# A change to a kernel

A Trainium2 kernel in raw Bass. Each change is traced through the code before it is run; then its result is given, and at the end why.

## The inputs

From the reference program:

~~~python
kernel_name = 'mk_adaln_d1_jaxref_r4_863b99'
~~~

The reference program's inputs, by name, type and shape:

~~~text
L0_attn_x: float32 [8, 1024, 256]
L0_attn_wq: float32 [256, 256]
L0_attn_wk_a: float32 [64, 256]
L0_attn_wk_b: float32 [256, 64]
L0_attn_wv_a: float32 [64, 256]
L0_attn_wv_b: float32 [256, 64]
L0_attn_wo: float32 [256, 256]
L0_ffn_wqkv: float32 [2, 256, 1536]
L0_ffn_q_scale: float32 [2, 64]
L0_ffn_k_scale: float32 [2, 64]
L0_ffn_wo: float32 [2, 512, 256]
L0_ffn_ln_g: float32 [2, 256]
L0_ffn_ln_b: float32 [2, 256]
L0_ffn_w1: float32 [2, 256, 1364]
L0_ffn_b1: float32 [2, 1364]
L0_ffn_w2: float32 [2, 682, 256]
L0_ffn_b2: float32 [2, 256]
L0_c: float32 [8, 256]
L0_wmod: float32 [256, 1536]
~~~

## The kernel

This version passes the check below. Parts that the changes do not touch are left out, as marked.

~~~python
from contextlib import ExitStack
import numpy as np
import concourse.bass as bass
from concourse import mybir
ALU = mybir.AluOpType
ACT = mybir.ActivationFunctionType
AX = mybir.AxisListType
F32 = mybir.dt.float32
BF16 = mybir.dt.bfloat16
F32R = mybir.dt.float32r
I32 = mybir.dt.int32
P = 128
B, N, D = 8, 1024, 256
KT = D // P
# ... lines 15 to 26 left out
CT = 4
CH = CT * P
NC = B * N // CH
# ... lines 30 to 44 left out
X_BUFS = NW
class Signal:
    def __init__(self, sem, per=1):
        self.sem, self.per, self.k = sem, per, 0
    def upto(self, n, c=None):
        return n * self.per + (self.per if c is None else c)
# ... lines 51 to 67 left out
        self.sems, self.per = sems, per
    def upto(self, n):
        return n // len(self.sems) * self.per + self.per
def constants():
    f = np.float32
    ident = np.eye(P, dtype=f)
# ... lines 74 to 98 left out
        mod_d = dram("mod_d", [B, 6, D])
        parts_d = dram("parts_d", [2, 2, D, B, N])
        v_d = dram("v_d", [B, N, NH * 2 * HD])
        att_d = dram("att_d", [B, N, D])
        x1_d = dram("x1_d", [B, N, D])
# ... lines 104 to 106 left out
        ident = ctx.enter_context(nc.sbuf_tensor("ident", [P, P], F32))
        ws = window_signals(nc, ctx)
        wh = WindowHead(nc, ctx)
# ... lines 110 to 115 left out
                "wo": first.enter_context(nc.sbuf_tensor("woT", [P, KT, D], F32)),
# ... lines 117 to 129 left out
def rows(x, n):
    flat = x.rearrange("b n c -> (b n) c").rearrange("(q t p) c -> q p t c", p=P, t=CT)
    return flat[bass.ds(n, 1)].rearrange("q p t c -> (q p) t c")
# ... lines 133 to 136 left out
def padded(x, n, unit):
    per = N // unit
    flat = x[bass.ds(n // per, 1), bass.ds((n % per) * unit + 1, unit), :]
    return flat.rearrange("b (t p) c -> p (b t) c", p=P)
def setup(nc, a, ident, w, mod_d, trig_d, hi_d):
    with ExitStack() as ctx:
        def sb(name, shape, dt=F32):
            return ctx.enter_context(nc.sbuf_tensor(name, shape, dt))
# ... lines 145 to 164 left out
        loaded, turned, steps, silu, stored = (sem("set_loaded"), sem("set_turned"), sem("set_steps"),
                                               sem("set_silu"), sem("set_stored"))
        small, modm = sem("set_small"), sem("set_mod")
        n_loads = [0]
        with nc.Block() as block:
            @block.sync
            def _(sp):
                def load(dst, src):
                    sp.dma_start(dst, src).then_inc(loaded, 16)
                    n_loads[0] += 16
# ... lines 175 to 205 left out
            def _(act):
                act.wait_ge(loaded, total)
                nc.scalar.activation(ce[:], cs[:], ACT.Exp, scale=-1.0).then_inc(silu, 1)
# ... lines 209 to 232 left out
            def _(dve):
# ... lines 234 to 268 left out
                link(nc.vector.tensor_copy(w["wo"][:].rearrange("p k n -> p (k n)"), ps[1][:]))
# ... lines 270 to 274 left out
                scale, gate = mods[:, 1:6:3, :], mods[:, 2:6:3, :]
# ... lines 276 to 282 left out
def layer_norm_steps(nc, dve, chain, n, steps, x, stats, mv, ve, rstd, tmp):
# ... lines 284 to 298 left out
LN_INCS = 3 + RSQRT_INCS
def projections(nc, x, ident, w, mod_d, parts_d, v_d):
    with ExitStack() as ctx:
        def sb(name, shape, dt=F32):
            return ctx.enter_context(nc.sbuf_tensor(name, shape, dt))
        def sig(name, per=1):
            return Signal(ctx.enter_context(nc.semaphore("pj_" + name)), per)
        def arrivals(name, per, bufs=2):
            return Arrivals([ctx.enter_context(nc.semaphore(f"pj_{name}{p}")) for p in range(bufs)], per)
        R = 4
        xt = sb("pj_x", [P, R, CT, D])
        mrow = sb("pj_mod", [P, R, 2, D])
        stats, mv = sb("pj_stats", [P, CT, 6]), sb("pj_mv", [P, CT, 2])
        ve, rstd, tmp = sb("pj_ve", [P, CT]), sb("pj_rstd", [P, CT]), sb("pj_tmp", [P, CT])
        xn = sb("pj_xn", [P, 2, CT, D])
        hm = sb("pj_hm", [P, 2, CT, D])
# ... lines 315 to 322 left out
        loaded = arrivals("loaded", 32, R)
        chain = sig("chain", LN_INCS)
        normed = sig("normed")
        modded = sig("modded", 2)
        turned = sig("turned")
# ... lines 328 to 333 left out
        stored = arrivals("stored", 16 * 5)
# ... lines 335 to 351 left out
        def later(n):
            return not isinstance(n, int) or n >= 2
        def again(n):
            return not isinstance(n, int) or n >= 1
        with nc.Block() as block:
            @block.sync
            def _(sp):
                def load(n, p):
                    if not isinstance(n, int):
                        sp.wait_ge(normed.sem, normed.upto(n - R))
                        sp.wait_ge(modded.sem, modded.upto(n - R))
                    sp.dma_start(xt[:, p], rows(x, n)).then_inc(loaded.sems[p], 16)
                    src = mod_d[bass.ds(n // 2, 1), 0:2, :].to_broadcast([P, 2, D])
                    sp.dma_start(mrow[:, p], src).then_inc(loaded.sems[p], 16)
                def store(n, p):
                    sp.wait_ge(lows.sem, lows.upto(n))
                    for qk in range(2):
                        for part in range(2):
                            dst = parts_d[qk, part].rearrange("(m p) b t -> p m b t", p=P)
                            dst = dst[:, :, bass.ds(n // 2, 1), bass.ds((n % 2) * CH, CH)]
                            sp.dma_start(dst.rearrange("p m b t -> p m (b t)"),
                                         parts[:, p, qk, part].bitcast(F32)).then_inc(stored.sems[p], 16)
                    sp.wait_ge(v_ready.sem, v_ready.upto(n))
                    sp.dma_start(rows(v_d, n), vs[:, p].rearrange("p t h c -> p t (h c)")).then_inc(stored.sems[p], 16)
# ... lines 376 to 386 left out
            def _(dve):
                nc.vector.memset(vs[:, :, :, :, HD:2 * HD], 1.0).then_inc(ones.sem, 1)
                def stats_of(n, r, steps):
                    if steps[0] == 0:
                        dve.wait_ge(loaded.sems[r], loaded.upto(n))
                    layer_norm_steps(nc, dve, chain, n, steps, xt[:, r], stats, mv, ve[:], rstd[:], tmp[:])
                def normalize(n, r):
                    dve.wait_ge(chain.sem, chain.upto(n))
                    if later(n):
                        dve.wait_ge(modded.sem, modded.upto(n - 2))
                    for t in range(CT):
                        last = nc.vector.tensor_scalar(xn[:, r % 2, t, :], xt[:, r, t, :], mv[:, t, 0:1],
                                                       rstd[:, t:t + 1], ALU.subtract, ALU.mult)
                    last.then_inc(normed.sem, 1)
# ... lines 401 to 404 left out
                def body(n, r, following=True):
                    if following:
                        stats_of(n + 2, (r + 2) % R, range(0, 6))
                    low(n, r % 2, 0)
                    if following:
                        stats_of(n + 2, (r + 2) % R, range(6, 10))
                    low(n, r % 2, 1)
                    if following:
                        stats_of(n + 2, (r + 2) % R, range(10, LN_INCS))
                        normalize(n + 2, (r + 2) % R)
# ... lines 415 to 419 left out
            def _(pool):
                def modulate(n, r):
                    p = r % 2
                    pool.wait_ge(normed.sem, normed.upto(n))
                    for t_in, t_out, row, op in ((xn, xn, 1, ALU.mult), (xn, hm, 0, ALU.add)):
# ... lines 425 to 428 left out
                        nc.gpsimd.tensor_tensor(t_out[:, p], t_in[:, p],
                                                mrow[:, r, row, :].unsqueeze(1).to_broadcast([P, CT, D]),
                                                op).then_inc(modded.sem, 1)
                def body(n, r, following=True):
                    if following:
                        modulate(n + 2, (r + 2) % R)
# ... lines 435 to 438 left out
            def _(pe):
                def turn(n, p):
                    pe.wait_ge(modded.sem, modded.upto(n))
                    if again(n):
                        pe.wait_ge(h_ready.sem, h_ready.upto(n - 1))
                    for t in range(CT):
                        for k in range(KT):
                            last = nc.tensor.transpose(pH[:, k, t * P:(t + 1) * P],
                                                       hm[:, p, t, k * P:(k + 1) * P], ident[:])
                    last.then_inc(turned.sem, 1)
# ... lines 449 to 482 left out
            def _(act):
                act.wait_ge(ones.sem, 1)
                def h_out(n, p):
                    act.wait_ge(turned.sem, turned.upto(n))
                    if later(n):
                        act.wait_ge(q_done.sem, q_done.upto(n - 2))
                    nc.scalar.copy(hT[:, p], pH[:]).then_inc(h_ready.sem, 1)
                def body(n, p, following=True):
# ... lines 491 to 493 left out
                    nc.scalar.copy(lat[:, p], pL[:, 0, :]).then_inc(lat_ready.sem, 1)
# ... lines 495 to 497 left out
                    nc.scalar.copy(parts[:, p, 0, 0], pQ[:]).then_inc(hi_ready.sem, 1)
                    act.wait_ge(k_done.sem, k_done.upto(n))
                    nc.scalar.copy(parts[:, p, 1, 0], pK[:]).then_inc(hi_ready.sem, 1)
# ... lines 501 to 510 left out
def full_attention(nc, a, ident, parts_d, v_d, att_d, trig_d, wh):
    KB = N // P
    HALF = N // 2
    QB = HALF // P
    PAIRS = GH // 2
    TOP = 64
# ... lines 517 to 525 left out
    with ExitStack() as ctx:
        def sb(name, shape, dt=F32):
            return ctx.enter_context(nc.sbuf_tensor(name, shape, dt))
        def sem(name):
            return ctx.enter_context(nc.semaphore("fa_" + name))
# ... lines 531 to 555 left out
        stored = [Signal(sem(f"stored{half}"), 16) for half in range(2)]
# ... lines 557 to 578 left out
        def drive(eng, body):
            for n in range(GROUPS):
                body(n, n % NB)
        with nc.Block() as block:
            @block.sync
            def _(sp):
                def load(n, s):
# ... lines 586 to 588 left out
                    for stack, qk, order in ((Qs, 0, Q_PARTS), (Ks, 1, K_PARTS)):
                        for slot, part in enumerate(order):
                            src = parts_d[qk, part].rearrange("(g a e d) b t -> e d g a b t", d=HD, e=2, a=PAIRS)
                            for e in range(2):
                                at = e * TOP + slot * HD
# ... lines 594 to 598 left out
                    src = v_d[bass.ds(b, 1), :, bass.ds(g * (GH * 2 * HD), GH * 2 * HD)]
                    sp.dma_start(V[:, s].rearrange("p k h c -> p k (h c)"),
                                 src.rearrange("b (k p) c -> p (b k) c", p=P)).then_inc(v_in.sems[s], 16)
                def max_rows(n, s, half):
                    sp.wait_ge(row_free, max_use(n, half) + 1)
                    for part in range(2):
                        for e in range(2):
                            for a in range(PAIRS):
                                at, col = e * TOP + SROWS + part, (e * PAIRS + a) * QB
                                dst = Qs[at:at + 1, s, a, half * HALF:(half + 1) * HALF].bitcast(F32)
                                src = nrow[col:col + QB, s, half, part, :].bitcast(F32)
                                sp.dma_start(dst, src).then_inc(max_in[half].sems[s], 16)
                def store(n, half):
                    sp.wait_ge(row_free, sums_use(n, half) + 1)
                    b, g = n // NG, n % NG
                    dst = att_d[bass.ds(b, 1), half * HALF:(half + 1) * HALF, bass.ds(g * (GH * HD), GH * HD)]
                    sp.dma_start(dst.rearrange("b (k p) c -> p (b k) c", p=P),
                                 att[:, half]).then_inc(stored[half].sem, 16)
# ... lines 617 to 636 left out
            def _(pool):
                for i in range(wh.PIECES):
                    wh.high(pool, nc.gpsimd.tensor_copy, 0, i)
                    wh.low(pool, 0, i)
            @block.tensor
            def _(pe):
# ... lines 643 to 650 left out
                def row_scores(n, s, j):
# ... lines 652 to 655 left out
                    for e in range(2):
                        at = e * TOP
                        last = nc.tensor.matmul(slot[:, e, :], Qs[at:at + SROWS, s, a, q * P:(q + 1) * P],
                                                Ks[at:at + SROWS, s, a, kh * HALF:(kh + 1) * HALF],
                                                start=True, stop=True)
                    last.then_inc(row_full, 1)
                def turn_max(n, half):
                    pe.wait_ge(neg.sem, neg.upto(n, half + 1))
                    slot = row_slot()
                    nc.tensor.transpose(slot[0:MCOLS, 0, 0:P], nm[:, half, :], ident[:]).then_inc(row_full, 1)
                def scores(n, s, k, a):
# ... lines 667 to 672 left out
                    for e in range(2):
                        at = e * TOP
                        nc.tensor.matmul(pS[:, (s * exped.per + u + e) % T, :],
                                         Ks[at:at + SROWS + 2, s, a, kb * P:(kb + 1) * P],
                                         Qs[at:at + SROWS + 2, s, a, half * HALF:(half + 1) * HALF],
# ... lines 678 to 691 left out
                def turn_sums(n, half):
                    pe.wait_ge(o_out.sem, o_out.upto(n, half + 1))
                    slot = row_slot()
                    for t in range(QB):
                        last = nc.tensor.transpose(slot[:, 0, t * P:(t + 1) * P], OT[:, half, t * P:(t + 1) * P],
                                                   ident[:])
# ... lines 698 to 724 left out
                drive(pe, body)
                sums(GROUPS - 1, (GROUPS - 1) % NB, STEPS - 1)
                turn_sums(GROUPS - 1, 1)
            @block.scalar
            def _(act):
                def copy_out(n, half):
# ... lines 731 to 733 left out
                    nc.scalar.copy(OT[:, half, :], pO[:]).then_inc(o_out.sem, 1)
# ... lines 735 to 747 left out
                drive(act, body)
                copy_out(GROUPS - 1, 1)
            @block.vector
            def _(dve):
# ... lines 752 to 756 left out
                def row_slot():
# ... lines 758 to 760 left out
                    first = base if isinstance(base, int) else 0
# ... lines 762 to 770 left out
                def max_out(n, s, half):
# ... lines 772 to 774 left out
                    nc.vector.tensor_tensor(nrow[:, s, half, 1, :], neg_row, nrow[:, s, half, 0, :].bitcast(F32),
                                            ALU.subtract).then_inc(row_free, 1)
                def divide(n, half):
# ... lines 778 to 783 left out
                    nc.vector.tensor_tensor(dst, r[:, :, 0:HD],
                                            rec[:, half, :].unsqueeze(2).to_broadcast([P, QB * GH, HD]),
                                            ALU.mult).then_inc(row_free, 1)
# ... lines 787 to 794 left out
                    negative(n, 1)
                    for k in range(STEPS):
                        if k == KB and not is_last(n):
                            negative(n + 1, 0)
                        if not is_last(n):
                            row_max(2 * k)
                            row_max(2 * k + 1)
                        if k == 0:
                            max_out(n, s, 1)
                        if k == 2 and not is_first(n):
                            divide(n - 1, 1)
                        if k == KB and not is_last(n):
                            max_out(n + 1, (s + 1) % NB, 0)
                        if k == KB + 2:
                            divide(n, 0)
                drive(dve, body)
                divide(GROUPS - 1, 1)
def attention_out(nc, x, ident, w, mod_d, att_d, x1_d, lo_dst, hi_dst, wh, ws):
    with ExitStack() as ctx:
        def sb(name, shape, dt=F32):
            return ctx.enter_context(nc.sbuf_tensor(name, shape, dt))
        def sig(name, per=1):
            return Signal(ctx.enter_context(nc.semaphore("ao_" + name)), per)
# ... lines 818 to 964 stand in the diff
        def sb(name, shape, dt=F32):
            return ctx.enter_context(nc.sbuf_tensor("wa_" + name, shape, dt))
        def sems(name):
            return [ctx.enter_context(nc.semaphore(f"wa{layer}_{name}")) for layer in range(DEPTH)]
        self.nc = nc
        self.wqkv = sb("wqkv", [P, 2, KT, 3 * INNER], F32R)
        self.wo = sb("wo", [P, 2, INNER // P, D], F32R)
        self.trig = sb("trig", [P, NW, 4, DH])
        self.mask = sb("mask", [P, 2 * WIN])
        self.xs = sb("xs", [P, X_BUFS, 2, P])
        self.xo = sb("xo", [P, X_BUFS, P])
        self.x2 = sb("x2", [P, 2, 2, P])
        self.w_in, self.w_high, self.w_low = sems("w_in"), sems("w_high"), sems("w_low")
    def stage(self, ctx, layer):
        self.qkv_in = ctx.enter_context(self.nc.sbuf_tensor(f"wa{layer}_qkv_in", [P, KT, 3 * INNER], F32))
        self.wo_in = ctx.enter_context(self.nc.sbuf_tensor(f"wa{layer}_wo_in", [P, INNER // P, D], F32))
    def load_weights(self, sp, a, trig_d, layer):
        for dst, src in ((self.qkv_in[:], a["L0_ffn_wqkv"][layer].rearrange("(k p) n -> p k n", p=P)),
                         (self.wo_in[:], a["L0_ffn_wo"][layer].rearrange("(k p) n -> p k n", p=P)),
                         (self.trig[:].rearrange("p w a c -> p w (a c)"),
                          trig_d[layer].rearrange("w p c -> p w c")),
                         (self.mask[:], a["mask"][1])):
            sp.dma_start(dst, src).then_inc(self.w_in[layer], 16)
    def loaded(self, eng, layer):
        eng.wait_ge(self.w_in[layer], 16 * 4)
    def piece(self, i):
# ... lines 991 to 994 left out
        return self.wo_in[:, hp], self.wo[:, 0, hp], self.wo[:, 1, hp]
    def high(self, eng, copy, layer, i):
        raw, high, _ = self.piece(i)
        if i == 0:
            self.loaded(eng, layer)
        copy(high, raw).then_inc(self.w_high[layer], 1)
    def low(self, pool, layer, i):
        raw, high, low = self.piece(i)
        pool.wait_ge(self.w_high[layer], i + 1)
        self.nc.gpsimd.tensor_tensor(low, raw, high.bitcast(F32), ALU.subtract).then_inc(self.w_low[layer], 1)
    def ready(self, eng, layer):
        eng.wait_ge(self.w_low[layer], self.PIECES)
    def load_x(self, sp, s, src, n):
        lo_s, hi_s = src
        r, b, t = n % X_BUFS, n // NW, n % NW
        for dst, rows_ in ((self.xs[:, r, 0, :], lo_s[b, t * P:(t + 1) * P, :]),
                           (self.xs[:, r, 1, :], hi_s[b, t * P:(t + 1) * P, :]),
                           (self.xo[:, r, :], hi_s[b, t * P + 1:(t + 1) * P + 1, :])):
            sp.dma_start(dst, rows_).then_inc(s["x_in"].sems[r], 16)
class FeedForwardHead:
    PIECES = 6
    FULL = (HB - 1) * P
    LAST = P // 2
    def __init__(self, nc, ctx):
        def sb(name, shape, dt=F32):
            return ctx.enter_context(nc.sbuf_tensor("ff_" + name, shape, dt))
        def sems(name):
            return [ctx.enter_context(nc.semaphore(f"ff{layer}_{name}")) for layer in range(DEPTH)]
# ... lines 1023 to 1032 left out
        self.stats, self.mv = sb("stats", [P, CT, 6]), sb("mv", [P, CT, 2])
        self.ve, self.rstd, self.tmp = sb("ve", [P, CT]), sb("rstd", [P, CT]), sb("tmp", [P, CT])
# ... lines 1035 to 1043 left out
    def load_weights(self, sp, a, layer):
        full, last = self.FULL, self.LAST
        sp.wait_ge(self.zeroed[layer], 3)
        w1_rows = a["L0_ffn_w1"][layer].rearrange("(k p) n -> p k n", p=P)
        loads = [
# ... lines 1049 to 1054 left out
            (self.b2[:], a["L0_ffn_b2"][layer:layer + 1, :].to_broadcast([P, D])),
        ]
        with self.nc.allow_non_contiguous_dma(reason="short vectors, once per layer"):
            for half in range(2):
                row = a["L0_ffn_b1"][layer, half * HID:(half + 1) * HID]
                loads.append((self.b1[:, half, 0:HB - 1], row[0:full].rearrange("(k p) -> p k", p=P)))
                loads.append((self.b1[half * last:half * last + HL, half, HB - 1:HB],
                              row[full:HID].rearrange("(p k) -> p k", k=1)))
            loads.append((self.lg[:], a["L0_ffn_ln_g"][layer].rearrange("(k p) -> p k", p=P)))
            loads.append((self.lb[:], a["L0_ffn_ln_b"][layer].rearrange("(k p) -> p k", p=P)))
            for dst, src in loads:
                sp.dma_start(dst, src).then_inc(self.w_in[layer], 16)
    def loaded(self, eng, layer):
        eng.wait_ge(self.w_in[layer], 16 * 13)
# ... lines 1069 to 1074 left out
    def high(self, eng, copy, layer, i):
        raw, high, _ = self.piece(i)
        if i == 0:
            self.loaded(eng, layer)
        copy(high, raw).then_inc(self.w_high[layer], 1)
    def low(self, pool, layer, i):
        raw, high, low = self.piece(i)
        pool.wait_ge(self.w_high[layer], i + 1)
        self.nc.gpsimd.tensor_tensor(low, raw, high.bitcast(F32), ALU.subtract).then_inc(self.w_low[layer], 1)
    def ready(self, eng, layer):
        eng.wait_ge(self.w_low[layer], self.PIECES)
    def load_x(self, sp, s, src, n):
        lo_s, hi_s = src
        p = n % 2
        for dst, rows_ in ((self.hx[:, p, :, 0:P], rows(lo_s, n)), (self.hx[:, p, :, P:D], shifted(hi_s, n, CH)),
                           (self.xo[:, p], padded(hi_s, n, CH))):
            sp.dma_start(dst, rows_).then_inc(s["x_in"].sems[p], 16)
    def norm(self, dve, s, layer, n, steps):
        c, p, at = s["chain"], n % 2, layer * NC + n
        if steps[0] == 0:
            dve.wait_ge(s["x_in"].sems[p], s["x_in"].upto(at))
        layer_norm_steps(self.nc, dve, c, at, [k for k in steps if k < LN_INCS], self.hx[:, p], self.stats, self.mv,
                         self.ve[:], self.rstd[:], self.tmp[:])
        if steps[-1] == LN_INCS:
            dve.wait_ge(c.sem, c.upto(at))
            if n >= 2:
                dve.wait_ge(s["turned"].sem, s["turned"].upto(at - 2))
            for t in range(CT):
                last = self.nc.vector.tensor_scalar(self.hn[:, p, t, :], self.hx[:, p, t, :], self.mv[:, t, 0:1],
                                                    self.rstd[:, t:t + 1], ALU.subtract, ALU.mult)
            last.then_inc(s["normed"].sem, 1)
def window_signals(nc, ctx):
    pairs = HEADS // 2
    per = dict(
        x_turned=1, x_high=1, xT_ready=1,
        qk_done=2, v_done=1, v_ready=1,
        squared=2, chain=4, newton=POOL_RSQRT_INCS, scaled=1, rotated=4,
# ... lines 1112 to 1114 left out
        projected=1, added=1,
    )
    signals = {name: Signal(ctx.enter_context(nc.semaphore("wa_" + name)), k) for name, k in per.items()}
    for name, bufs, k in (("x_in", X_BUFS, 48), ("stored", 2, 32)):
        signals[name] = Arrivals([ctx.enter_context(nc.semaphore(f"wa_{name}{p}")) for p in range(bufs)], k)
    return signals
def window_attention(nc, a, layer, ident, src, dst, wh, s, fh, fs):
    TILES = B * NW
    PAIRS = HEADS // 2
    R = WIN_BUFS
# ... lines 1125 to 1127 left out
    with ExitStack() as ctx:
        def sb(name, shape, dt=F32):
            return ctx.enter_context(nc.sbuf_tensor(f"wa{layer}_{name}", shape, dt))
        def pb(name, shape):
            return ctx.enter_context(nc.psum_tensor(f"wa{layer}_{name}", shape, F32))
        fh.stage(ctx, layer)
        wqkv, wo, trig, mask, xs, xo, x2 = wh.wqkv, wh.wo, wh.trig, wh.mask, wh.xs, wh.xo, wh.x2
# ... lines 1135 to 1149 left out
        pT = sb("pT", [P, 2, 2, 2, P])
        oT = sb("oT", [P, 2, PAIRS, P], F32R)
        gate = sb("gate", [P, PAIRS])
        pQK, pV, pM = pb("pQK", [P, 2, INNER]), pb("pV", [P, INNER]), pb("pM", [P, 512])
        pS, pP, pO = pb("pS", [P, 2, 512]), pb("pP", [P, 512]), pb("pO", [P, PAIRS, P])
        pX, pY = pM[:, 0:D], pM[:, D:2 * D]
# ... lines 1156 to 1171 left out
        def drive(eng, body):
            for i in range(TILES + 3):
                body(i, i % NW)
        with nc.Block() as block:
            @block.sync
            def _(sp):
                def store(n, p):
                    sp.wait_ge(s["added"].sem, s["added"].upto(g(n)))
                    b, t = n // NW, n % NW
                    flat = lo_t[bass.ds(b, 1), bass.ds(t * P, P), :].rearrange("b p c -> (b p) c")
                    sp.dma_start(flat, x2[:, p, 0, :]).then_inc(s["stored"].sems[p], 16)
                    flat = hi_t[bass.ds(b, 1), bass.ds(t * P + 1, P), :].rearrange("b p c -> (b p) c")
                    sp.dma_start(flat, x2[:, p, 1, :]).then_inc(s["stored"].sems[p], 16)
# ... lines 1185 to 1187 left out
                        sp.wait_ge(fs["stored"].sems[0], fs["stored"].upto(base // CT - 2))
                        sp.wait_ge(fs["stored"].sems[1], fs["stored"].upto(base // CT - 1))
# ... lines 1190 to 1194 left out
                        sp.wait_ge(s["stored"].sems[0], s["stored"].upto(g(2 * CT - 2)))
                        sp.wait_ge(s["stored"].sems[1], s["stored"].upto(g(2 * CT - 1)))
# ... lines 1197 to 1199 left out
            def _(pe):
# ... lines 1201 to 1207 left out
                def project(n, j):
# ... lines 1209 to 1238 left out
                def scores(n, w, grp):
# ... lines 1240 to 1245 left out
                    for hp in (2 * grp, 2 * grp + 1):
                        for hh in range(2):
                            at = hh * DH
# ... lines 1249 to 1253 left out
                def turn_p(n, w, hp):
# ... lines 1255 to 1257 left out
                    for hh in range(2):
                        for side in sides(w):
                            at = (hh * 2 + side) * P
# ... lines 1261 to 1275 left out
                def project_out(n):
# ... lines 1277 to 1281 left out
                    last.then_inc(s["projected"].sem, 1)
# ... lines 1283 to 1316 left out
            def _(act):
                def x_out(n):
# ... lines 1319 to 1321 left out
                    nc.scalar.copy(xT[:, 0].rearrange("p k t -> p (k t)"), pX).then_inc(s["x_high"].sem, 1)
                def square(n, j):
                    act.wait_ge(s["qk_done"].sem, s["qk_done"].upto(g(n), j + 1))
                    if not early(n, 1):
                        act.wait_ge(s["chain"].sem, s["chain"].upto(g(n - 1), j + 1))
                    nc.scalar.activation(sq[:, j * INNER:(j + 1) * INNER], pQK[:, j, :],
                                         ACT.Square).then_inc(s["squared"].sem, 1)
                def v_out(n, r):
# ... lines 1330 to 1332 left out
                    nc.scalar.copy(V[:, r].rearrange("p h c -> p (h c)"), pV[:]).then_inc(s["v_ready"].sem, 1)
                def q_out(n, p):
# ... lines 1335 to 1337 left out
                    nc.scalar.copy(qT[:, p].rearrange("p a t -> p (a t)"), pM[:]).then_inc(s["q_ready"].sem, 1)
# ... lines 1339 to 1344 left out
                def exponentials(n, w, hp):
# ... lines 1346 to 1349 left out
                    for hh in range(2):
                        h = 2 * hp + hh
                        last = nc.scalar.activation(pr[:, hp % 2, hh, lo:], sm[:, hp % 2, hh, lo:], ACT.Exp,
                                                    bias=mn[:, p, h:h + 1], scale=-1.0,
# ... lines 1354 to 1366 left out
                        act.wait_ge(s["projected"].sem, s["projected"].upto(g(n - 1)))
# ... lines 1368 to 1401 left out
            def _(pool):
                def weigh(n, w, hp):
                    p, lo = w % 2, first_key(w)
                    pool.wait_ge(s["inverse"].sem, s["inverse"].upto(g(n), hp + 1))
                    if not fresh(n, hp):
                        pool.wait_ge(s["p_turned"].sem, g(n) * PAIRS + hp - 1)
                    inv = ri[:, p, 2 * hp:2 * hp + 2].unsqueeze(2).to_broadcast([P, 2, 2 * WIN - lo])
                    nc.gpsimd.tensor_tensor(pn[:, hp % 2, :, lo:], pr[:, hp % 2, :, lo:], inv,
                                            ALU.mult).then_inc(s["weighted"].sem, 1)
                def newton(n):
                    c = s["newton"]
                    pool.wait_ge(s["chain"].sem, s["chain"].upto(g(n)))
# ... lines 1414 to 1421 left out
                def body(i, w):
                    if within(i - 2):
                        for hp in range(PAIRS):
                            weigh(i - 2, (w - 2) % NW, hp)
                    if within(i):
                        newton(i)
                    if 0 <= i - SPLIT_AT < fh.PIECES:
                        fh.low(pool, layer, i - SPLIT_AT)
                drive(pool, body)
            @block.vector
            def _(dve):
# ... lines 1433 to 1477 left out
                def scale(n):
# ... lines 1479 to 1483 left out
                def rotate(n, w, step):
                    c = s["rotated"]
                    hd = DH // 2
                    if step < 2:
                        at, other = step * hd, hd - step * hd
# ... lines 1489 to 1502 left out
                def add(n, r):
                    dve.wait_ge(s["projected"].sem, s["projected"].upto(g(n)))
                    dve.wait_ge(s["x_in"].sems[r], s["x_in"].upto(g(n)))
                    if not early(n, 2):
                        dve.wait_ge(s["stored"].sems[r % 2], s["stored"].upto(g(n - 2)))
                    nc.vector.tensor_tensor(x2[:, r % 2, 0, :], pY[:, 0:P], xs[:, r, 0, :], ALU.add)
                    nc.vector.tensor_tensor(x2[:, r % 2, 1, :], pY[:, P:D], xo[:, r, :],
                                            ALU.add).then_inc(s["added"].sem, 1)
# ... lines 1511 to 1547 left out
def ffn_signals(nc, ctx):
    per = dict(
        chain=LN_INCS, normed=1, biased=2, turned=1, hT_ready=2 * KT, h_split=1,
        gated=HB, lifted=HB - 1, gelu=HB, mixed=HB, u_high=HB, u_split=HB, y_done=1, summed=1, scaled=1, final=1,
# ... lines 1552 to 1556 left out
def feed_forward(nc, a, layer, ident, src, dst, x1_d, mod_d, trig_d, out, wh, ws, fh, s):
# ... lines 1558 to 1560 left out
    with ExitStack() as ctx:
        def sb(name, shape, dt=F32):
            return ctx.enter_context(nc.sbuf_tensor(f"ff{layer}_{name}", shape, dt))
# ... lines 1564 to 1574 left out
            x1 = sb("x1", [P, 2, CT, D])
# ... lines 1576 to 1581 left out
        pY = ctx.enter_context(nc.psum_tensor(f"ff{layer}_pY", [P, CT, D], F32))
        LAST = fh.LAST
# ... lines 1584 to 1588 left out
        def drive(body):
            for n in range(NC):
                body(n, n % 2)
# ... lines 1592 to 1594 left out
                def load(n):
                    sp.wait_ge(s["normed"].sem, s["normed"].upto(g(n - 2)))
                    sp.wait_ge(s["biased"].sem, s["biased"].upto(g(n - 2)))
                    fh.load_x(sp, s, src, n)
# ... lines 1599 to 1609 left out
                                         yo[:, p, 2 * half:2 * half + 2]).then_inc(s["stored"].sems[p], 16)
                    else:
                        sp.wait_ge(s["summed"].sem, s["summed"].upto(g(n)))
                        sp.dma_start(rows(dst[0], n), y[:, p, :, 0:P]).then_inc(s["stored"].sems[p], 16)
                        sp.dma_start(padded(dst[1], n, CH), y[:, p, :, P:D]).then_inc(s["stored"].sems[p], 16)
# ... lines 1615 to 1618 left out
                sp.wait_ge(ws["stored"].sems[0], ws["stored"].upto(tiles - 2))
                sp.wait_ge(ws["stored"].sems[1], ws["stored"].upto(tiles - 1))
# ... lines 1621 to 1625 left out
                            sp.wait_ge(s["stored"].sems[chunk], s["stored"].upto(g(chunk)))
# ... lines 1627 to 1634 left out
                    sp.wait_ge(s["stored"].sems[0], s["stored"].upto(g(NC - 2)))
                    sp.wait_ge(s["stored"].sems[1], s["stored"].upto(g(NC - 1)))
# ... lines 1637 to 1651 left out
                        dve.wait_ge(s["gated"].sem, s["gated"].upto(g(n - 2)))
# ... lines 1653 to 1661 left out
                            dve.wait_ge(s["stored"].sems[p], s["stored"].upto(g(n - 2)))
                    nc.vector.tensor_tensor(y[:, p], pY[:], xb[:, p], ALU.add).then_inc(s["summed"].sem, 1)
                NORM_PARTS = (range(0, 6), range(6, 12), range(12, LN_INCS + 1))
                def body(n, p, following=True):
                    for j in range(HB):
                        mix(n, j)
                        if following and j < len(NORM_PARTS):
                            fh.norm(dve, s, layer, n + 1, NORM_PARTS[j])
                    if following:
                        split_h(n + 1, 1 - p)
                    finish(n, p)
# ... lines 1673 to 1705 left out
                            pool.wait_ge(s["stored"].sems[p], s["stored"].upto(g(n - 2)))
# ... lines 1707 to 1713 left out
                def turn(n, p):
                    pe.wait_ge(s["normed"].sem, s["normed"].upto(g(n)))
                    if not early(n, 1):
                        pe.wait_ge(s["hT_ready"].sem, s["hT_ready"].upto(g(n - 1)))
                    for t in range(CT):
                        for k in range(KT):
                            last = nc.tensor.transpose(pH[:, k, t * P:(t + 1) * P],
                                                       hn[:, p, t, k * P:(k + 1) * P], ident[:])
                    last.then_inc(s["turned"].sem, 1)
# ... lines 1723 to 1762 left out
                    act.wait_ge(s["turned"].sem, s["turned"].upto(g(n)))
# ... lines 1764 to 1766 left out
                        act.wait_ge(s["gated"].sem, s["gated"].upto(g(n - 2)))
# ... lines 1768 to 1772 left out
                    act.wait_ge(s["gated"].sem, s["gated"].upto(g(n), j + 1))
# ... lines 1774 to 1784 left out
                def body(n, p, following=True):
                    gelu(n, 0)
                    for j in range(1, HB):
                        gelu(n, j)
                        u_high(n, j - 1)
                    u_high(n, HB - 1)
                    if following:
                        h_out(n + 1, 1 - p)
# ... lines 1793 to 1815 left out
~~~

## The check

Each version is built for the chip and then run in the instruction-level simulator with its race detector on. The run must end, and the outputs must be finite and agree with the reference within bounds. A version can fail by a data race, a semaphore race, a deadlock, NaN or inf, wrong values, a read of memory that it has not written, or a refusal by the build. The simulator fills memory that was never written with NaN and refuses most reads of bytes that still belong to an earlier tile. The race detector takes semaphore waits and drains, with what follows from them, as order. Queue order serves between TensorE's matmuls and transposes, except in the row-tile case below; on another engine it does not order a compute instruction's write after an earlier compute instruction's read, whatever the distance. It also counts as data races, when nothing orders them, two engines on one PSUM bank and 32-partition quadrant, reads included; two matmuls from different row tiles of one tiling mode into one bank and quadrant; and two Pool instructions in which different Q7 cores both read or both write the same 16 partitions, the cores being counted from each operand's start partition. A wait on an engine's compute instruction covers its earlier compute instructions. Most reads of SBUF or PSUM bytes last written under another tensor's name are refused, padding included.

## Change 1, to the kernel above

~~~diff
--- before.py
+++ after.py
@@ -818,147 +818,186 @@
         def arrivals(name, per, bufs=2):
             return Arrivals([ctx.enter_context(nc.semaphore(f"ao_{name}{p}")) for p in range(bufs)], per)
         R = 4
+        NP = NC // 2
+        RB = 3
         at = sb("ao_att", [P, R, CT, D])
         xt = sb("ao_x", [P, R, CT, D])
-        mrow = sb("ao_mod", [P, R, 3, D])
-        aT = sb("ao_aT", [P, KT, CH])
+        mrow = sb("ao_mod", [P, RB, 3, D])
+        wg = sb("ao_wg", [P, 2, KT, D])
+        aT = sb("ao_aT", [P, 2, KT, CH])
         x1 = sb("ao_x1", [P, R, CT, D])
-        stats, mv = sb("ao_stats", [P, CT, 6]), sb("ao_mv", [P, CT, 2])
-        ve, rstd, tmp = sb("ao_ve", [P, CT]), sb("ao_rstd", [P, CT]), sb("ao_tmp", [P, CT])
+        stats, mv = sb("ao_stats", [P, 2 * CT, 6]), sb("ao_mv", [P, 2, 2 * CT, 2])
+        ve, tmp = sb("ao_ve", [P, 2 * CT]), sb("ao_tmp", [P, 2 * CT])
+        rstd, shift = sb("ao_rstd", [P, 2, 2 * CT]), sb("ao_shift", [P, 2, 2 * CT])
         xn = sb("ao_xn", [P, 2, CT, D])
         hm = sb("ao_hm", [P, 2, CT, D])
-        pT = ctx.enter_context(nc.psum_tensor("ao_pT", [P, KT, CH], F32))
-        pY = ctx.enter_context(nc.psum_tensor("ao_pY", [P, CT, D], F32))
-        loaded = arrivals("loaded", 48, R)
+        pT = ctx.enter_context(nc.psum_tensor("ao_pT", [P, 2, KT, CH], F32))
+        pY = ctx.enter_context(nc.psum_tensor("ao_pY", [P, 2, CT, D], F32))
+        rows_in = arrivals("rows_in", 16, RB)
+        loaded = arrivals("loaded", 32, R)
         turned, aT_ready, projected = sig("turned"), sig("aT_ready"), sig("projected")
-        gated = sig("gated", 2)
+        weighed, gated = sig("weighed"), sig("gated")
         chain = sig("chain", LN_INCS)
+        offset = sig("offset")
         normed = sig("normed")
         modded = sig("modded", 2)
-        stored = arrivals("stored", 48, R)
-        def later(n):
-            return not isinstance(n, int) or n >= 2
-        def again(n):
-            return not isinstance(n, int) or n >= 1
-        def drive(eng, body):
-            for n in range(R):
-                body(n, n)
-            with eng.Fori(1, NC // R) as i:
-                for r in range(R):
-                    body(i * R + r, r)
+        kept = arrivals("kept", 16, R)
+        stored = arrivals("stored", 32)
         with nc.Block() as block:
             @block.sync
             def _(sp):
-                def load(n, p):
-                    if not isinstance(n, int):
-                        sp.wait_ge(modded.sem, modded.upto(n - R))
-                    sp.dma_start(at[:, p], rows(att_d, n)).then_inc(loaded.sems[p], 16)
-                    sp.dma_start(xt[:, p], rows(x, n)).then_inc(loaded.sems[p], 16)
-                    src = mod_d[bass.ds(n // 2, 1), 2:5, :].to_broadcast([P, 3, D])
-                    sp.dma_start(mrow[:, p], src).then_inc(loaded.sems[p], 16)
-                def store(n, r):
+                def load_rows(b):
+                    if b >= RB:
+                        sp.wait_ge(modded.sem, modded.upto(2 * (b - RB) + 1))
+                    sp.dma_start(mrow[:, b % RB], mod_d[b:b + 1, 2:5, :].to_broadcast([P, 3, D])
+                                 ).then_inc(rows_in.sems[b % RB], 16)
+                def load(n):
+                    if n >= R:
+                        sp.wait_ge(turned.sem, turned.upto(n - R))
+                        sp.wait_ge(gated.sem, gated.upto(n - R))
+                    sp.dma_start(at[:, n % R], rows(att_d, n)).then_inc(loaded.sems[n % R], 16)
+                    sp.dma_start(xt[:, n % R], rows(x, n)).then_inc(loaded.sems[n % R], 16)
+                def store_sum(n):
                     sp.wait_ge(gated.sem, gated.upto(n))
-                    sp.dma_start(rows(x1_d, n), x1[:, r]).then_inc(stored.sems[r], 16)
+                    sp.dma_start(rows(x1_d, n), x1[:, n % R]).then_inc(kept.sems[n % R], 16)
+                def store(n):
                     sp.wait_ge(modded.sem, modded.upto(n))
-                    sp.dma_start(rows(lo_dst, n), hm[:, r % 2, :, 0:P]).then_inc(stored.sems[r], 16)
-                    sp.dma_start(padded(hi_dst, n, CH), hm[:, r % 2, :, P:D]).then_inc(stored.sems[r], 16)
-                for n in range(R):
-                    load(n, n)
-                with sp.Fori(0, NC // R - 1) as i:
-                    for r in range(R):
-                        store(i * R + r, r)
-                        load(i * R + R + r, r)
-                for i, n in enumerate(range(NC - R, NC)):
-                    for tile in range(i * X_BUFS // R, (i + 1) * X_BUFS // R):
-                        sp.wait_ge(stored.sems[tile // CT], stored.upto(tile // CT))
-                        wh.load_x(sp, ws, (lo_dst, hi_dst), tile)
-                    store(n, n % R)
+                    sp.dma_start(rows(lo_dst, n), hm[:, n % 2, :, 0:P]).then_inc(stored.sems[n % 2], 16)
+                    sp.dma_start(padded(hi_dst, n, CH), hm[:, n % 2, :, P:D]).then_inc(stored.sems[n % 2], 16)
+                    if n % 2 == 1 and n // 2 + RB < B:
+                        load_rows(n // 2 + RB)
+                load(0)
+                load_rows(0)
+                load(1)
+                load(2)
+                load(3)
+                load_rows(1)
+                load_rows(2)
+                for n in range(NC + 2):
+                    if n + R < NC:
+                        load(n + R)
+                    if n < NC:
+                        store_sum(n)
+                    if n >= NC - 2:
+                        chunk = n - NC + 2
+                        for tile in range(chunk * X_BUFS // 4, (chunk + 1) * X_BUFS // 4):
+                            sp.wait_ge(stored.sems[tile // CT], stored.upto(tile // CT))
+                            wh.load_x(sp, ws, (lo_dst, hi_dst), tile)
+                    if n >= 2:
+                        store(n - 2)
+                for p in range(2):
+                    sp.wait_ge(stored.sems[p], stored.upto(NC - 2 + p))
                 for n in range(NC - R, NC):
-                    sp.wait_ge(stored.sems[n % R], stored.upto(n))
+                    sp.wait_ge(kept.sems[n % R], kept.upto(n))
             @block.tensor
             def _(pe):
-                def body(n, r):
-                    pe.wait_ge(loaded.sems[r], loaded.upto(n))
-                    if again(n):
-                        pe.wait_ge(aT_ready.sem, aT_ready.upto(n - 1))
+                def turn(n):
+                    pe.wait_ge(loaded.sems[n % R], loaded.upto(n))
+                    if n >= 2:
+                        pe.wait_ge(aT_ready.sem, aT_ready.upto(n - 2))
                     for t in range(CT):
                         for k in range(KT):
-                            last = nc.tensor.transpose(pT[:, k, t * P:(t + 1) * P],
-                                                       at[:, r, t, k * P:(k + 1) * P], ident[:])
+                            last = nc.tensor.transpose(pT[:, n % 2, k, t * P:(t + 1) * P],
+                                                       at[:, n % R, t, k * P:(k + 1) * P], ident[:])
                     last.then_inc(turned.sem, 1)
+                def project(n):
                     pe.wait_ge(aT_ready.sem, aT_ready.upto(n))
-                    if again(n):
-                        pe.wait_ge(gated.sem, gated.upto(n - 1, 1))
+                    pe.wait_ge(weighed.sem, weighed.upto(n // 2))
+                    if n >= 2:
+                        pe.wait_ge(gated.sem, gated.upto(n - 2))
                     for t in range(CT):
                         for k in range(KT):
-                            last = nc.tensor.matmul(pY[:, t, :], aT[:, k, t * P:(t + 1) * P], w["wo"][:, k, :],
-                                                    start=(k == 0), stop=(k == KT - 1))
+                            last = nc.tensor.matmul(pY[:, n % 2, t, :], aT[:, n % 2, k, t * P:(t + 1) * P],
+                                                    wg[:, n // 2 % 2, k, :], start=(k == 0), stop=(k == KT - 1))
                     last.then_inc(projected.sem, 1)
-                drive(pe, body)
+                turn(0)
+                for n in range(NC):
+                    if n + 1 < NC:
+                        turn(n + 1)
+                    project(n)
             @block.scalar
             def _(act):
-                def body(n, r):
+                def a_out(n):
                     act.wait_ge(turned.sem, turned.upto(n))
-                    if again(n):
-                        act.wait_ge(projected.sem, projected.upto(n - 1))
-                    nc.scalar.copy(aT[:], pT[:]).then_inc(aT_ready.sem, 1)
-                drive(act, body)
+                    if n >= 2:
+                        act.wait_ge(projected.sem, projected.upto(n - 2))
+                    nc.scalar.copy(aT[:, n % 2], pT[:, n % 2]).then_inc(aT_ready.sem, 1)
+                def normalize(n):
+                    b = n // 2
+                    act.wait_ge(offset.sem, offset.upto(b))
+                    if n >= 2:
+                        act.wait_ge(modded.sem, modded.upto(n - 2))
+                    for t in range(CT):
+                        at_ = n % 2 * CT + t
+                        last = nc.scalar.activation(xn[:, n % 2, t, :], x1[:, n % R, t, :], ACT.Identity,
+                                                    bias=shift[:, b % 2, at_:at_ + 1],
+                                                    scale=rstd[:, b % 2, at_:at_ + 1])
+                    last.then_inc(normed.sem, 1)
+                for n in range(NC + R):
+                    if n < NC:
+                        a_out(n)
+                    if n >= R:
+                        normalize(n - R)
             @block.vector
             def _(dve):
-                def gate(n, r):
-                    dve.wait_ge(loaded.sems[r], loaded.upto(n))
+                def weigh(b):
+                    dve.wait_ge(rows_in.sems[b % RB], rows_in.upto(b))
+                    if b >= 2:
+                        dve.wait_ge(projected.sem, projected.upto(2 * b - 3))
+                    nc.vector.tensor_tensor(wg[:, b % 2], w["wo"][:],
+                                            mrow[:, b % RB, 0, :].unsqueeze(1).to_broadcast([P, KT, D]),
+                                            ALU.mult).then_inc(weighed.sem, 1)
+                def add(n):
+                    dve.wait_ge(loaded.sems[n % R], loaded.upto(n))
                     dve.wait_ge(projected.sem, projected.upto(n))
-                    if not (isinstance(n, int) and n < R):
-                        dve.wait_ge(stored.sems[r], stored.upto(n - R))
-                    row = mrow[:, r, 0, :].unsqueeze(1).to_broadcast([P, CT, D])
-                    nc.vector.tensor_tensor(x1[:, r], pY[:], row, ALU.mult).then_inc(gated.sem, 1)
-                def add(n, r):
-                    dve.wait_ge(gated.sem, gated.upto(n, 1))
-                    nc.vector.tensor_tensor(x1[:, r], x1[:, r], xt[:, r], ALU.add).then_inc(gated.sem, 1)
-                def stats_of(n, r, steps):
+                    if n >= R:
+                        dve.wait_ge(kept.sems[n % R], kept.upto(n - R))
+                        dve.wait_ge(normed.sem, normed.upto(n - R))
+                    nc.vector.tensor_tensor(x1[:, n % R], pY[:, n % 2], xt[:, n % R], ALU.add).then_inc(gated.sem, 1)
+                def stats_of(b, steps):
+                    r = 2 * b % R
                     if steps[0] == 0:
-                        dve.wait_ge(gated.sem, gated.upto(n))
-                    layer_norm_steps(nc, dve, chain, n, steps, x1[:, r], stats, mv, ve[:], rstd[:], tmp[:])
-                def normalize(n, r):
-                    dve.wait_ge(chain.sem, chain.upto(n))
-                    if later(n):
-                        dve.wait_ge(modded.sem, modded.upto(n - 2))
-                    for t in range(CT):
-                        last = nc.vector.tensor_scalar(xn[:, r % 2, t, :], x1[:, r, t, :], mv[:, t, 0:1],
-                                                       rstd[:, t:t + 1], ALU.subtract, ALU.mult)
-                    last.then_inc(normed.sem, 1)
-                def body(n, r, following=True):
-                    stats_of(n, r, range(0, 6))
-                    if following:
-                        gate(n + 1, (r + 1) % R)
-                    stats_of(n, r, range(6, 8))
-                    if following:
-                        add(n + 1, (r + 1) % R)
-                    stats_of(n, r, range(8, LN_INCS))
-                    normalize(n, r)
-                gate(0, 0)
-                add(0, 0)
-                for n in range(R):
-                    body(n, n)
-                with dve.Fori(1, NC // R - 1) as i:
-                    for r in range(R):
-                        body(i * R + r, r)
-                for n in range(NC - R, NC):
-                    body(n, n % R, following=n + 1 < NC)
-            @block.gpsimd
-            def _(pool):
-                def body(n, r):
-                    p = r % 2
-                    pool.wait_ge(normed.sem, normed.upto(n))
-                    for t_in, t_out, row, op in ((xn, xn, 2, ALU.mult), (xn, hm, 1, ALU.add)):
-                        if row == 1:
-                            pool.wait_ge(modded.sem, modded.upto(n, 1))
-                            if later(n):
-                                pool.wait_ge(stored.sems[(r - 2) % R], stored.upto(n - 2))
-                        nc.gpsimd.tensor_tensor(t_out[:, p], t_in[:, p],
-                                                mrow[:, r, row, :].unsqueeze(1).to_broadcast([P, CT, D]),
-                                                op).then_inc(modded.sem, 1)
-                drive(pool, body)
+                        dve.wait_ge(gated.sem, gated.upto(2 * b + 1))
+                    layer_norm_steps(nc, dve, chain, b, steps, x1[:, r:r + 2].rearrange("p r t c -> p (r t) c"), stats,
+                                     mv[:, b % 2], ve[:], rstd[:, b % 2], tmp[:])
+                def offsets(b):
+                    dve.wait_ge(chain.sem, chain.upto(b))
+                    nc.vector.scalar_tensor_tensor(out=shift[:, b % 2], in0=mv[:, b % 2, :, 0], scalar=-1.0,
+                                                   in1=rstd[:, b % 2], op0=ALU.mult,
+                                                   op1=ALU.mult).then_inc(offset.sem, 1)
+                def modulate(n):
+                    row = mrow[:, n // 2 % RB]
+                    dve.wait_ge(normed.sem, normed.upto(n))
+                    nc.vector.tensor_tensor(xn[:, n % 2], xn[:, n % 2],
+                                            row[:, 2, :].unsqueeze(1).to_broadcast([P, CT, D]),
+                                            ALU.mult).then_inc(modded.sem, 1)
+                    dve.wait_ge(modded.sem, modded.upto(n, 1))
+                    if n >= 2:
+                        dve.wait_ge(stored.sems[n % 2], stored.upto(n - 2))
+                    nc.vector.tensor_tensor(hm[:, n % 2], xn[:, n % 2],
+                                            row[:, 1, :].unsqueeze(1).to_broadcast([P, CT, D]),
+                                            ALU.add).then_inc(modded.sem, 1)
+                weigh(0)
+                add(0)
+                add(1)
+                for b in range(NP):
+                    more = b + 1 < NP
+                    if more:
+                        weigh(b + 1)
+                    stats_of(b, range(0, 2))
+                    if more:
+                        add(2 * b + 2)
+                    if b > 0:
+                        modulate(2 * b - 2)
+                    stats_of(b, range(2, 6))
+                    if more:
+                        add(2 * b + 3)
+                    stats_of(b, range(6, LN_INCS))
+                    offsets(b)
+                    if b > 0:
+                        modulate(2 * b - 1)
+                modulate(NC - 2)
+                modulate(NC - 1)
 class WindowHead:
     PIECES = 6
     def __init__(self, nc, ctx):
~~~

### Trace

1. The diff has one hunk, the body of `attention_out`.
 - Constants: `NP`, `RB = 3`.
 - SBUF: `mrow` shrinks to 3 slots per batch; `wg` is new; `aT` gets 2 slots; `stats`, `mv`, `ve`, `rstd`, `tmp` widen to 8 columns; `shift` is new.
 - PSUM: `pT` and `pY` get 2 slots each.
 - Semaphores: `rows_in` (3×16), `loaded` (4×32), `weighed`, `gated` (now 1 per chunk), `offset`, `kept` (4×16), `stored` (2×32).
 - SP: `load_rows`, `load`, `store_sum`, `store`, unrolled over 18 trips.
 - PE: `turn` one chunk ahead of `project`, which uses `wg`.
 - ACT: `a_out`, and normalization by `Identity`, four chunks late.
 - DVE: `weigh`, `add`, paired statistics, `offsets`, `modulate`. The Pool block goes.

2. Sizes. `NC` = 8·1024/512 = 16 and `NP` = 8. `mrow` falls from 12 to 9 KiB, `wg` adds 4 KiB, `aT` adds 4 KiB, and the small tensors add well under 1 KiB. Growth is about 5 KiB and the resident total is not printed. `pT` is 2·2·512·4 = 8 KiB and `pY` is 2·4·256·4 = 8 KiB, so all 8 banks are used exactly. `window_attention` allocates its own PSUM set, including `pQK`, `pS` and `pO`, under its own `ExitStack`; no PSUM tensor is seen to live across phases.

3. PSUM sharing. Each slot of `pT` is two whole banks, and so is each slot of `pY`. `turn(n)` waits `aT_ready.upto(n - 2)`, so PE writes the slot ACT has finished. `project(n)` waits `gated.upto(n - 2)`, so the DVE read of that slot is over. In a `pY` bank two 256-column groups follow each other, k=0 then k=1 for each t. The Trainium skill's PSUM page says a first matmul clears the bank's bits and not its data; the earlier group is complete by then.

4. Does folding the gate into the weights keep the values? Output columns are scaled by row 2 of `mod_d`, and `wg[p,k,c] = wo·gate[c]` scales the same columns. Chunks 2b and 2b+1 belong to batch b, matched by `wg[:, n // 2 % 2]`. `weigh(b)` rewrites slot b%2 after `projected.upto(2*b - 3)`, the last chunk of batch b-2. `project(n)` waits `weighed.upto(n // 2)`. This closes.

5. `mrow` reuse. `load_rows(3)` is issued in `store(1)` and waits `modded.upto(1)` = 4. The modulations of chunks 0 and 1 have read slot 0 by then, and `weigh(0)`, earlier on DVE, is covered. `load_rows(7)` comes from `store(9)`; `store(11)` would ask for 8 and is stopped by `< B`. `weigh(b)` waits on `rows_in` before any read of the slot.

6. Inputs and `x1`. `load(4)` waits for turned 1 and gated 1, so both readers of slot 0 are done. `add(4)` waits `kept` 16 on slot 0 and `normed.upto(0)`. Do the statistics of batch 0, also a DVE read, precede that write? `normalize(0)` waits `offset.upto(0)`, and `offsets(0)` waits `chain.upto(0)`, so the chain is finished through ACT. This does not lean on DVE queue order.

7. Small tensors at batch b+2. `offsets(b)` reads `mv` and `rstd`; ACT reads `rstd` and `shift` up to chunk 2b+1. In iteration b+1 DVE ends with `modulate(2b+1)`, which waits `normed.upto(2b+1)`. All those reads are over before batch b+2 touches the slot. `stats`, `ve` and `tmp` have one slot; `offsets(b)` waits for the full chain before batch b+1 writes them.

8. `xn` and `hm`. `normalize(n)` waits for both modulations of n-2. The in-place multiply is followed by a wait on `modded.upto(n, 1)` before the add. `hm` slot n%2 is rewritten after `stored.upto(n - 2)`, and `store(n)` waits for both modulations.

9. Deadlock, first trips. SP at n=0 issues `load(4)` after gated 1, from `add(0)`. DVE in b=0 needs projected 4 for `add(3)`; PE runs `turn(4)` before `project(3)`, needing only `load(4)` and `aT_ready` 3. `offsets(0)` follows. In b=1, `add(4)` needs `normed` 1. ACT reaches `normalize(0)` after `a_out(4)`, which needs projected 3. `project(4)` follows `turn(5)`, needing `load(5)` at SP n=1, free after gated 2. This moves.

10. Deadlock, general trip b. `add(2b+3)` needs `turn(2b+4)`, hence `load(2b+4)` at the start of SP trip 2b. SP has first passed `store(2b-3)`, which needs `modulate(2b-3)`, done at the end of b-1. `weigh(b+1)` needs `load_rows(b+1)`, issued at the end of trip 2b-1 after that same store. `modulate(2b-2)` needs `store(2b-4)` in trip 2b-2, reachable after gated 2b-1. No cycle.

11. Last trips. In b=7 no `add` runs; `modulate(12)` waits for `normalize(12)`, which needs `offset` 7, already given. After the loop `modulate(14)` waits for `normalize(14)`, freed by `offset` 8 and modded chunk 12. SP trips 16 and 17 store 14 and 15. No engine is left waiting.

12. The window loads. `X_BUFS = NW`, and a batch of 1024 rows in tiles of 128 gives 8. Trips 14 to 17 take tiles 0–1, 2–3, 4–5, 6–7. `tile // CT` is 0 or 1, valid for two semaphores, and `upto` gives 32. Could store 2 meet the wait for store 0? `store(2)` needs `modulate(2)`, which itself waits for 32 on that semaphore. Tile 4 reads padded row 512 from chunk 0, already waited for. Closing waits on `stored` and `kept` cover all stores.

13. Operands. `scalar_tensor_tensor` gives (−mean)·rstd on [P, 8]; `activation` takes [P, 1] scale and bias, which the Trainium skill's ScalarE page allows, so the result is (x−mean)·rstd. Both DVE SBUF inputs start at partition 0.

14. Does `layer_norm_steps` handle eight row tiles? Its body is left out. It receives `x`, `stats` and `mv` with 8 on the tile axis; a hard count of `CT` inside would leave half unwritten. The printed lines do not decide this, so no fault can be laid there.

15. Weighing. No printed line yields a race, cycle or wrong value. The riskiest new access is the overwrite of `x1` by `add(n)`, closed by `normed.upto(n - R)` with `kept.upto(n - R)`. What remains is the unseen norm helper and the SBUF total. The forecast is a pass.

Verdict before the run: it passes the check (chance of passing: 80 in 100).

### Result

The version passed the check. It also gave the right result on a Trainium2 chip.

## Why change 1 passed

A near version deadlocked:

~~~text
DeadlockException: Deadlock detected!
simulate(): machine quiescent with 5 timeline(s) still parked — deadlock:
  Core 0: DVE waits for SP, SP waits for DVE.
  The program has branches, so an instruction said to be still to come may never run.
  Core 0: DVE is stuck at I-20580 (EventSemaphore, just before kernel.py:938): ao_rows_in0 (Sem194) is 16 and must be >= 32. SP I-19885 (DMACopy, kernel.py:850) would add 16, but comes 8 instructions after I-19873, where SP is stuck; 2 more instructions would add to it.
[cut]
~~~

From that version to this one (the hunks that bear on the fault; 2 others are left out):

~~~diff
--- before.py
+++ after.py
@@ -820,7 +820,8 @@
         R = 4
         NP = NC // 2
+        RB = 3
         at = sb("ao_att", [P, R, CT, D])
         xt = sb("ao_x", [P, R, CT, D])
-        mrow = sb("ao_mod", [P, 2, 3, D])
+        mrow = sb("ao_mod", [P, RB, 3, D])
         wg = sb("ao_wg", [P, 2, KT, D])
         aT = sb("ao_aT", [P, 2, KT, CH])
@@ -833,5 +834,5 @@
         pT = ctx.enter_context(nc.psum_tensor("ao_pT", [P, 2, KT, CH], F32))
         pY = ctx.enter_context(nc.psum_tensor("ao_pY", [P, 2, CT, D], F32))
-        rows_in = arrivals("rows_in", 16)
+        rows_in = arrivals("rows_in", 16, RB)
         loaded = arrivals("loaded", 32, R)
         turned, aT_ready, projected = sig("turned"), sig("aT_ready"), sig("projected")
@@ -841,13 +842,14 @@
         normed = sig("normed")
         modded = sig("modded", 2)
-        stored = arrivals("stored", 48, R)
+        kept = arrivals("kept", 16, R)
+        stored = arrivals("stored", 32)
         with nc.Block() as block:
             @block.sync
             def _(sp):
                 def load_rows(b):
-                    if b >= 2:
-                        sp.wait_ge(modded.sem, modded.upto(2 * b - 3))
-                    sp.dma_start(mrow[:, b % 2], mod_d[b:b + 1, 2:5, :].to_broadcast([P, 3, D])
-                                 ).then_inc(rows_in.sems[b % 2], 16)
+                    if b >= RB:
+                        sp.wait_ge(modded.sem, modded.upto(2 * (b - RB) + 1))
+                    sp.dma_start(mrow[:, b % RB], mod_d[b:b + 1, 2:5, :].to_broadcast([P, 3, D])
+                                 ).then_inc(rows_in.sems[b % RB], 16)
                 def load(n):
                     if n >= R:
@@ -856,11 +858,13 @@
                     sp.dma_start(at[:, n % R], rows(att_d, n)).then_inc(loaded.sems[n % R], 16)
                     sp.dma_start(xt[:, n % R], rows(x, n)).then_inc(loaded.sems[n % R], 16)
+                def store_sum(n):
+                    sp.wait_ge(gated.sem, gated.upto(n))
+                    sp.dma_start(rows(x1_d, n), x1[:, n % R]).then_inc(kept.sems[n % R], 16)
                 def store(n):
-                    r = n % R
-                    sp.wait_ge(gated.sem, gated.upto(n))
-                    sp.dma_start(rows(x1_d, n), x1[:, r]).then_inc(stored.sems[r], 16)
                     sp.wait_ge(modded.sem, modded.upto(n))
-                    sp.dma_start(rows(lo_dst, n), hm[:, n % 2, :, 0:P]).then_inc(stored.sems[r], 16)
-                    sp.dma_start(padded(hi_dst, n, CH), hm[:, n % 2, :, P:D]).then_inc(stored.sems[r], 16)
+                    sp.dma_start(rows(lo_dst, n), hm[:, n % 2, :, 0:P]).then_inc(stored.sems[n % 2], 16)
+                    sp.dma_start(padded(hi_dst, n, CH), hm[:, n % 2, :, P:D]).then_inc(stored.sems[n % 2], 16)
+                    if n % 2 == 1 and n // 2 + RB < B:
+                        load_rows(n // 2 + RB)
                 load(0)
                 load_rows(0)
@@ -869,16 +873,21 @@
                 load(3)
                 load_rows(1)
-                for n in range(NC):
-                    if n >= NC - R:
-                        for tile in range((n - NC + R) * X_BUFS // R, (n - NC + R + 1) * X_BUFS // R):
+                load_rows(2)
+                for n in range(NC + 2):
+                    if n + R < NC:
+                        load(n + R)
+                    if n < NC:
+                        store_sum(n)
+                    if n >= NC - 2:
+                        chunk = n - NC + 2
+                        for tile in range(chunk * X_BUFS // 4, (chunk + 1) * X_BUFS // 4):
                             sp.wait_ge(stored.sems[tile // CT], stored.upto(tile // CT))
                             wh.load_x(sp, ws, (lo_dst, hi_dst), tile)
-                    if n + R < NC:
-                        load(n + R)
-                    store(n)
-                    if n % 2 == 1 and n // 2 + 2 < B:
-                        load_rows(n // 2 + 2)
+                    if n >= 2:
+                        store(n - 2)
+                for p in range(2):
+                    sp.wait_ge(stored.sems[p], stored.upto(NC - 2 + p))
                 for n in range(NC - R, NC):
-                    sp.wait_ge(stored.sems[n % R], stored.upto(n))
+                    sp.wait_ge(kept.sems[n % R], kept.upto(n))
             @block.tensor
             def _(pe):
@@ -933,9 +942,9 @@
             def _(dve):
                 def weigh(b):
-                    dve.wait_ge(rows_in.sems[b % 2], rows_in.upto(b))
+                    dve.wait_ge(rows_in.sems[b % RB], rows_in.upto(b))
                     if b >= 2:
                         dve.wait_ge(projected.sem, projected.upto(2 * b - 3))
                     nc.vector.tensor_tensor(wg[:, b % 2], w["wo"][:],
-                                            mrow[:, b % 2, 0, :].unsqueeze(1).to_broadcast([P, KT, D]),
+                                            mrow[:, b % RB, 0, :].unsqueeze(1).to_broadcast([P, KT, D]),
                                             ALU.mult).then_inc(weighed.sem, 1)
                 def add(n):
@@ -943,5 +952,5 @@
                     dve.wait_ge(projected.sem, projected.upto(n))
                     if n >= R:
-                        dve.wait_ge(stored.sems[n % R], stored.upto(n - R))
+                        dve.wait_ge(kept.sems[n % R], kept.upto(n - R))
                         dve.wait_ge(normed.sem, normed.upto(n - R))
                     nc.vector.tensor_tensor(x1[:, n % R], pY[:, n % 2], xt[:, n % R], ALU.add).then_inc(gated.sem, 1)
~~~

The easiest break is a cycle between SP and DVE. DVE runs `weigh(b + 1)` and `add(2 * b + 2)` before `modulate(2 * b - 2)`, while SP's `store` waits for that modulation.

In the near version `load_rows(2)` stood after `store(1)`, itself after `store(0)`. `store(0)` waits `modded.upto(0)`, but `modulate(0)` follows `weigh(2)` on DVE. The message shows this: ao_rows_in0 is 16 and must be 32, which is `rows_in.upto(2)` with two slots. The two further adders are batches 4 and 6. SP is likely stuck in `store(0)`; the message does not print its wait.

With `RB = 3`, `load_rows(2)` is issued before the loop. `load_rows(3)` follows `store(1)`, whose `modulate(1)` ends iteration b=1, ahead of `weigh(3)` in b=2.

By the code, a second cycle lay behind (not run). `add(4)` waited `stored.upto(n - R)`, 48, which included the `hm` stores of chunk 0, so it needed `modulate(0)`, which comes later. Now `kept` counts only the `x1` store, and `store_sum(0)` needs only `gated`. The `hm` stores run two trips later.

The rule comes from the code and the message: a wait must not depend on work queued behind it on its own engine.

The trace in hindsight. Steps 9 and 10 decided it: `load_rows(b+1)` hangs on `modulate(2b-3)`, finished at the end of iteration b-1, before `weigh(b+1)`. The recount agrees: `store(2b-3)` loads batch b+1.



Step 10 leaves out the `kept` wait of `add(2b+2)`. It closes through `store_sum(2b-2)` in trip 2b-2, before `store(2b-4)`. Step 6 treats that wait only as a race matter.

Step 14 rested on the left-out body of `layer_norm_steps`, step 2 on an unprinted SBUF total, and step 12 on a left-out `NW`, inferred as 8. The pass settles the first two; the chip's right result agrees.

To carry over. When a kernel delays a consumer by some chunks, check for each load queued behind a store on SP, and each buffer reuse counted by that store's semaphore, that the engine waiting for it has already run its own part of the work the store awaits.
